# A change to a kernel

A Trainium2 kernel in raw Bass. Each change is traced through the code before it is run; then its result is given, and at the end why.

## The inputs

From the reference program:

~~~python
kernel_name = 'mk_adj_resnorm_d4_adj_r2_29c656'
~~~

The reference program's inputs, by name, type and shape:

~~~text
x: float32 [16, 512, 128]
adj: float32 [512, 512]
L0_gnn_w3_w: float32 [128, 256]
L0_gnn_w3_b: float32 [128]
L0_gnn_u3_w: float32 [128, 128]
L0_gnn_u3_b: float32 [128]
L0_gnn_w4_w: float32 [128, 256]
L0_gnn_w4_b: float32 [128]
L0_gnn_w5_w: float32 [128, 256]
L0_gnn_w5_b: float32 [128]
L0_gnn_u5_w: float32 [128, 128]
L0_gnn_u5_b: float32 [128]
L1_gnn_Theta1: float32 [640, 128]
L1_gnn_bias: float32 [128]
L2_gnn_q: float32 [128, 128]
L2_gnn_k: float32 [128, 128]
L2_gnn_v: float32 [128, 128]
L3_gnn_Ws: float32 [3, 128, 128]
L3_gnn_bias: float32 [128]
~~~

## The kernel

This version passes the check below. Parts that the changes do not touch are left out, as marked.

~~~python
from contextlib import ExitStack
import concourse.bass as bass
from concourse import mybir
F32 = mybir.dt.float32
F32R = mybir.dt.float32r
ALU = mybir.AluOpType
ACT = mybir.ActivationFunctionType
AX_X = mybir.AxisListType.X
P = 128
LANES = 4
STEPS = 5
EPS = 1e-5
STAGES = [("X0", 0)]
for step in range(STEPS):
# ... lines 15 to 66 stand in the diff
        self.j, self.period, self.begun_before = j, period, begun_before
        self.first = isinstance(period, int) and period == begun_before
    def upto(self, signal, j):
        a_batch = given(signal, J - 1)
        return self.period * a_batch + (given(signal, j) - self.begun_before * a_batch)
    def now(self, signal):
        return self.upto(signal, self.j)
    def before(self, signal):
# ... lines 75 to 101 stand in the diff
            return ctx.enter_context(nc.sbuf_tensor(name, shape, dt))
        def sem(name):
            return ctx.enter_context(nc.semaphore(name))
        def lanes(name, shape, dt=F32):
            return [sb(f"{name}{k}", shape, dt) for k in range(LANES)]
        At_f = sb("At_f", [P, C, N])
        adj_hi, adj_lo = sb("adj_hi", [P, C, N], F32R), sb("adj_lo", [P, C, N], F32R)
        adjT_hi, adjT_lo = sb("adjT_hi", [P, C, N], F32R), sb("adjT_lo", [P, C, N], F32R)
        lapT_hi, lapT_lo = sb("lapT_hi", [P, C, N], F32R), sb("lapT_lo", [P, C, N], F32R)
        ONES_W, W4, W34, W5, U3, U5H, T0, T1, T2, QK, VV, L0, L1, L2 = range(-1, 13)
        NW = 13
        w_hi, w_lo = sb("w_hi", [P, NW, P], F32R), sb("w_lo", [P, NW, P], F32R)
        ident = sb("ident", [P, P])
        ones = sb("ones", [P, P])
        cols = sb("cols", [P, 16])
# ... lines 117 to 123 left out
        x_nat = lanes("x_nat", [P, C, P])
        n_hi, n_lo = lanes("n_hi", [P, C, P], F32R), lanes("n_lo", [P, C, P], F32R)
        hT = lanes("hT", [P, N])
        t_hi, t_lo = lanes("t_hi", [P, N], F32R), lanes("t_lo", [P, N], F32R)
        m_hi, m_lo = lanes("m_hi", [P, N], F32R), lanes("m_lo", [P, N], F32R)
        q_hi, q_lo = lanes("q_hi", [P, N], F32R), lanes("q_lo", [P, N], F32R)
        r_buf, z_buf, v_buf = lanes("r_buf", [P, N]), lanes("z_buf", [P, N]), lanes("v_buf", [P, N])
        stats = lanes("stats", [P, C, 6])
        moments = lanes("moments", [P, C, 2])
        rstd = lanes("rstd", [P, 4, C])
        recip = lanes("recip", [P, C])
        bank0 = [ctx.enter_context(nc.psum_tensor(f"bank0_{k}", [P, N], F32)) for k in range(LANES)]
        bank1 = [ctx.enter_context(nc.psum_tensor(f"bank1_{k}", [P, N], F32)) for k in range(LANES)]
        sig = {s: [sem(f"{s}_{k}") for k in range(LANES)] for s in GIVEN}
        loaded = [sem(f"loaded_{k}") for k in range(LANES)]
        x_nat_free = [sem(f"x_nat_free_{k}") for k in range(LANES)]
# ... lines 140 to 149 left out
        wraw = [x_nat[k] for k in range(LANES)]
        wsum = v_buf
# ... lines 152 to 159 left out
        ws_raw = hT[0]
        v_raw = hT[1]
        @block.sync
        def _(sp):
            for c in range(C):
                sp.dma_start(A_f[c][:], adj_rows[:, c, :]).then_inc(adj_loaded, 16)
            for dst, src in [(R_W3A, w3_w[:, 0:P]), (R_W3B, w3_w[:, P:2 * P]), (R_W4A, w4_w[:, 0:P]),
                             (R_W4B, w4_w[:, P:2 * P]), (R_W5A, w5_w[:, 0:P]), (R_W5B, w5_w[:, P:2 * P]),
                             (R_U3, u3_w), (R_U5, u5_w), (R_Q, q_w), (R_K, k_w)]:
                sp.dma_start(raw(dst), src).then_inc(w_loaded, 16)
            for t in range(5):
                sp.dma_start(raw(R_TH + t), theta[t * P:(t + 1) * P, :]).then_inc(w_loaded, 16)
            sp.dma_start(ws_raw[:, 0:3 * P].rearrange("p (k o) -> p k o", k=3),
                         ws.rearrange("k f o -> f k o")).then_inc(w_loaded, 16)
            sp.dma_start(v_raw[:, 0:P], v_w).then_inc(w_loaded, 16)
            for n, b in enumerate([w3_b, w4_b, w5_b, u3_b, u5_b, bias1, bias3]):
                sp.dma_start(cols[:, n:n + 1], b.rearrange("(p a) -> p a", a=1)).then_inc(w_loaded, 16)
            for k in range(LANES):
# ... lines 178 to 184 stand in the diff
                sp.wait_ge(x_nat_free[k], 16 * GROUPS + 1)
# ... lines 186 to 195 stand in the diff
                for r in range(C):
                    mm = pe.transpose(bank0[c][:, r * P:(r + 1) * P], A_f[r][:, c * P:(c + 1) * P], ident[:])
                mm.then_inc(s_pe, 1)
            pe.wait_ge(w_loaded, W_ALL)
            pe.wait_ge(s_dve, 2)
            for n, src in enumerate([wsum[0][:, 0:P], wsum[0][:, P:2 * P], wsum[0][:, 2 * P:3 * P], raw(R_U3)]):
                mm = pe.transpose(bank1[0][:, n * P:(n + 1) * P], src, ident[:])
            mm.then_inc(s_pe, 1)
            for n, src in enumerate([raw(R_U5), raw(R_Q), raw(R_K)]):
                mm = pe.transpose(bank1[1][:, n * P:(n + 1) * P], src, ident[:])
            mm.then_inc(s_pe, 1)
            pe.wait_ge(s_dve, 3)
            pe.matmul(bank1[2][:, 0:P], wsum[1][:, 0:P], wsum[1][:, P:2 * P], start=True, stop=True).then_inc(s_pe, 1)
            pe.wait_ge(s_dve, 4)
            pe.wait_ge(s_act, 1)
            for c in range(C):
                for r in range(C):
                    mm = pe.transpose(bank0[c][:, r * P:(r + 1) * P], B_f[r][:, c * P:(c + 1) * P], ident[:])
# ... lines 214 to 220 stand in the diff
                def transposes(src):
# ... lines 222 to 325 stand in the diff
            for c in range(C):
                act.activation(adj_hi[:, c, :], A_f[c][:], ACT.Copy)
            for c in range(C):
                act.wait_ge(s_pe, c + 1)
                act.activation(At_f[:, c, :], bank0[c][:], ACT.Copy)
                mm = act.activation(adjT_hi[:, c, :], bank0[c][:], ACT.Copy)
            mm.then_inc(s_act, 1)
            act.wait_ge(s_dve, 4)
            for c in range(C):
                act.wait_ge(s_pe, 7 + c + 1)
                mm = act.activation(lapT_hi[:, c, :], bank0[c][:], ACT.Copy, scale=deg[:, 5, c:c + 1])
# ... lines 337 to 431 stand in the diff
            n_own = [0]
            def step(ins):
                n_own[0] += 1
                ins.then_inc(own, 1)
            def fence():
                dve.wait_ge(own, n_own[0])
            dve.memset(ones[:], 1.0).then_inc(s_ones, 1)
            dve.memset(eps[:], EPS)
            dve.memset(zeros[:], 0.0)
            dve.memset(neg_half[:], -0.5).then_inc(s_dve, 1)
            dve.wait_ge(w_loaded, W_ALL)
            step(dve.tensor_tensor(wsum[0][:, 0:P], raw(R_W4A), raw(R_W4B), ALU.add))
            step(dve.tensor_tensor(wsum[0][:, 3 * P:4 * P], raw(R_W3A), raw(R_W3B), ALU.add))
            fence()
            step(dve.tensor_tensor(wsum[0][:, P:2 * P], wsum[0][:, 3 * P:4 * P], wsum[0][:, 0:P], ALU.subtract))
            fence()
            dve.tensor_tensor(wsum[0][:, 2 * P:3 * P], raw(R_W5A), raw(R_W5B), ALU.add).then_inc(s_dve, 1)
            wf = [hT[2][:, 0:P], hT[2][:, P:2 * P], hT[2][:, 2 * P:3 * P], hT[2][:, 3 * P:4 * P],
                  hT[3][:, 0:P], hT[3][:, P:2 * P], hT[3][:, 2 * P:3 * P], hT[3][:, 3 * P:4 * P],
# ... lines 451 to 469 left out
            dve.tensor_copy(wsum[1][:, 0:2 * P], bank1[1][:, P:3 * P]).then_inc(s_dve, 1)
            for w, src in [(W4, bank1[0][:, 0:P]), (W34, bank1[0][:, P:2 * P]), (W5, bank1[0][:, 2 * P:3 * P]),
                           (U3, bank1[0][:, 3 * P:4 * P])]:
                step(dve.tensor_scalar(wf[w], src, 0.5, None, ALU.mult))
            step(dve.tensor_scalar(wf[U5H], bank1[1][:, 0:P], 0.25, None, ALU.mult))
            dve.wait_ge(s_pe, C + 3)
            step(dve.tensor_copy(wf[QK], bank1[2][:, 0:P]))
            fence()
            for w in range(NW):
                step(dve.tensor_copy(w_hi[:, w, :], wf[w]))
            fence()
            for w in range(NW):
                step(dve.tensor_tensor(w_lo[:, w, :], wf[w], w_hi[:, w, :].bitcast(F32), ALU.subtract))
            dve.wait_ge(s_act, 1)
            for c in range(C):
                step(dve.tensor_tensor(adj_lo[:, c, :], A_f[c][:], adj_hi[:, c, :].bitcast(F32), ALU.subtract))
                step(dve.tensor_tensor(adjT_lo[:, c, :], At_f[:, c, :], adjT_hi[:, c, :].bitcast(F32), ALU.subtract))
# ... lines 487 to 493 left out
            step(dve.scalar_tensor_tensor(deg[:, 3, :], deg[:, 0, :], 0.0, deg[:, 1, :], ALU.max, ALU.mult))
            fence()
            dve.tensor_tensor(deg[:, 0, :], deg[:, 3, :], deg[:, 2, :], ALU.add).then_inc(s_ones, 1)
            dve.wait_ge(s_const, 3)
            step(dve.tensor_tensor(deg[:, 2, :], deg[:, 4, :], deg[:, 1, :], ALU.mult))
            fence()
            step(dve.tensor_scalar(deg[:, 5, :], deg[:, 2, :], -1.0, None, ALU.mult))
            for c in range(C):
                step(dve.tensor_scalar(B_f[c][:], B_f[c][:], deg[:, 2, c:c + 1], None, ALU.mult))
            fence()
            dve.tensor_copy(deg[:, 3, :], deg[:, 5, :]).then_inc(s_dve, 1)
            for c in range(C):
                dve.wait_ge(s_pool, c + 1)
                dve.scalar_tensor_tensor(lapT_lo[:, c, :], bank0[c][:], deg[:, 5, c:c + 1],
# ... lines 508 to 556 stand in the diff
                    if kind == "VT":
                        for c in range(C):
                            mm = dve.scalar_tensor_tensor(x_nat[k][:, c, :], bank0[k][:, c * P:(c + 1) * P],
                                                          recip[k][:, c:c + 1], x_nat[k][:, c, :],
                                                          ALU.mult, ALU.add)
                    elif kind == "TL":
                        mm = dve.scalar_tensor_tensor(x_nat[k][:].rearrange("p c d -> p (c d)"), b0, 0.5,
                                                      x_in[k][:].rearrange("p c d -> p (c d)"), ALU.mult, ALU.add)
# ... lines 565 to 611 stand in the diff
            pool.affine_select(out=ident[:], in_=ones[:], compare_op=ALU.is_equal, fill=0.0, base=0,
                               pattern=[[-1, P]], channel_multiplier=1).then_inc(s_const, 1)
            pool.wait_ge(adj_loaded, 16 * C)
            for c in range(C):
                mm = pool.affine_select(out=B_f[c][:], in_=A_f[c][:], compare_op=ALU.not_equal, fill=0.0,
                                        base=c * P, pattern=[[-1, N]], channel_multiplier=1)
            mm.then_inc(s_const, 1)
# ... lines 619 to 652 stand in the diff
                            .then_inc(sig["e_sum"][k], 1)
                    else:
# ... lines 655 to 661 stand in the diff
def kernel(**inputs):
    import numpy as _np
    import concourse.bacc as _bacc
    from concourse import mybir as _mybir
    from concourse.bass_utils import run_bass_kernel_spmd as _run
    nc = _bacc.Bacc("TRN2", target_bir_lowering=False, num_devices=1)
    arrays, args = {}, []
    for name in _INS:
        a = _np.ascontiguousarray(inputs[name])
        arrays[f"in_{name}"] = a
        args.append(nc.dram_tensor(f"in_{name}", a.shape, _mybir.dt.from_np(a.dtype), kind="ExternalInput").ap())
    shape = _np.asarray(inputs['x']).shape
    args.append(nc.dram_tensor("out_0", shape, _mybir.dt.float32, kind="ExternalOutput").ap())
    resnorm_gnn(nc, *args)
    r = _run(nc, [arrays], core_ids=[0])
    return r.results[0]["out_0"]
~~~

## The check

Each version is built for the chip and then run in the instruction-level simulator with its race detector on. The run must end, and the outputs must be finite and agree with the reference within bounds. A version can fail by a data race, a semaphore race, a deadlock, NaN or inf, wrong values, a read of memory that it has not written, or a refusal by the build. The simulator fills memory that was never written with NaN and refuses most reads of bytes that still belong to an earlier tile. The race detector takes semaphore waits and drains, with what follows from them, as order. Queue order serves between TensorE's matmuls and transposes, except in the row-tile case below; on another engine it does not order a compute instruction's write after an earlier compute instruction's read, whatever the distance. It also counts as data races, when nothing orders them, two engines on one PSUM bank and 32-partition quadrant, reads included; two matmuls from different row tiles of one tiling mode into one bank and quadrant; and two Pool instructions in which different Q7 cores both read or both write the same 16 partitions, the cores being counted from each operand's start partition. A wait on an engine's compute instruction covers its earlier compute instructions. Most reads of SBUF or PSUM bytes last written under another tensor's name are refused, padding included.

## Change 1, to the kernel above

~~~diff
--- before.py
+++ after.py
@@ -15,52 +15,159 @@
     STAGES += [("A", 0), ("R", 0), ("U", 0), ("T", 0) if step < STEPS - 1 else ("TL", 0)]
 STAGES += [("XA", 1), ("Y", 1), ("YT", 1), ("Z", 1), ("ZT", 1)]
 STAGES += [("X2", 2), ("G", 2), ("S", 0), ("S", 1), ("S", 2), ("S", 3), ("O", 2), ("V", 2), ("VT", 2)]
-STAGES += [("XA", 3), ("Y", 3), ("YT", 3), ("Z", 3), ("ZT", 3)]
+STAGES += [("XA", 3), ("Y", 3), ("YT", 3), ("Z", 3), ("ZT3", 3)]
 J = len(STAGES)
-NORMS = [("TL", 0), ("ZT", 1), ("VT", 2), ("ZT", 3)]
-GIVEN = {
-    "bank0": ["X0", "R", "U", "T", "TL", "XA", "Y", "YT", "ZT", "X2", "S", "O", "VT"],
-    "bank1": ["A", "U", "XA", "Z", "G", "O", "V"],
-    "m_hi": ["A", "XA", "S", "O"],
-    "t_hi": ["X0", "T", "XA", "X2"],
-    "n_hi": ["X0", "T", "TL", "YT", ("ZT", 1), "VT"],
-    "q_hi": ["R", "G"],
-    "r_tanh": ["R", "S"],
-    "s_exp": ["S"],
-    "z_tanh": ["U"],
-    "v_tanh": ["U"],
-    "hT_copied": ["X0", "Y", "Z", "V"],
-    "normed": NORMS,
-    "m_lo": ["A", "XA", "S", "O"],
-    "t_lo": ["X0", "T", "XA", "X2"],
-    "n_lo": ["X0", "T", "TL", "YT", ("ZT", 1), "VT"],
-    "q_lo": ["R", "G"],
-    "rh": ["R"],
-    "h_kept": ["U"],
-    "v_taken": ["U"],
-    "h_new": ["U"],
-    "masked": ["S"],
-    "recip": ["O"],
-    "summed": NORMS,
-    "stats": NORMS,
-    "moments": NORMS,
-    "var_eps": NORMS,
-    "neg_mean": NORMS,
-    "rstd": NORMS,
-    "shift": NORMS,
-    "e_sum": ["S"],
+W = 3 * 0.216
+NORM = [
+    ("norm summed", "dve", 0.60, "summed", "bank0"),
+    ("norm stats", "dve", 0.81, "stats", "summed"),
+    ("norm moments", "dve", 0.45, "moments", "stats"),
+    ("norm var_eps", "pool", 0.15, "var_eps", "moments"),
+    ("norm neg_mean", "pool", 0.15, "neg_mean", "moments"),
+    ("norm rstd", "pool", 1.00, "rstd", "var_eps"),
+    ("norm shift", "pool", 0.15, "shift", "neg_mean rstd"),
+    ("norm normed", "act", 1.55, "normed", "shift"),
+]
+NORM_SPLIT = [
+    ("norm n_hi", "act", 0.52, "n_hi", "normed"),
+    ("norm n_lo", "pool", 1.23, "n_lo", "n_hi"),
+]
+OPS = {
+    "X0": [("X0 turn", "pe", 0.43, "bank0", "summed"),
+           ("X0 n_hi", "act", 0.52, "n_hi", ""),
+           ("X0 t_hi", "act", 0.48, "t_hi", "bank0"),
+           ("X0 hT", "act", 0.48, "hT_copied", "bank0"),
+           ("X0 n_lo", "dve", 0.60, "n_lo", "n_hi"),
+           ("X0 t_lo", "dve", 0.60, "t_lo", "t_hi hT_copied")],
+    "A": [("A hi", "pe", 8 * 0.216, None, "n_hi"),
+          ("A lo", "pe", 4 * 0.216, "bank1", "n_lo"),
+          ("A m_hi", "act", 0.48, "m_hi", "bank1"),
+          ("A m_lo", "dve", 0.60, "m_lo", "m_hi")],
+    "R": [("R u3", "pe", W, None, "t_hi t_lo"),
+          ("R w4", "pe", W, "bank0", "m_hi m_lo"),
+          ("R w5", "pe", W, None, "m_lo"),
+          ("R r_tanh", "act", 0.48, "r_tanh", "bank0"),
+          ("R rh", "dve", 0.60, "rh", "r_tanh"),
+          ("R q_hi", "act", 0.52, "q_hi", "rh"),
+          ("R q_lo", "dve", 0.60, "q_lo", "q_hi")],
+    "U": [("U w34", "pe", W, "bank0", "r_tanh"),
+          ("U z_tanh", "act", 0.48, "z_tanh", "bank0"),
+          ("U u5", "pe", W, "bank1", "q_lo"),
+          ("U h_kept", "dve", 0.60, "h_kept", "z_tanh q_lo"),
+          ("U v_tanh", "act", 0.48, "v_tanh", "bank1"),
+          ("U v_taken", "dve", 0.60, "v_taken", "v_tanh h_kept"),
+          ("U h_new", "dve", 0.60, "h_new", "v_taken")],
+    "T": [("T turn", "pe", 0.43, "bank0", "h_new"),
+          ("T n_hi", "act", 0.48, "n_hi", "bank0"),
+          ("T n_lo", "dve", 0.60, "n_lo", "n_hi"),
+          ("T t_hi", "act", 0.52, "t_hi", "h_new"),
+          ("T t_lo", "pool", 1.23, "t_lo", "t_hi")],
+    "TL": [("T turn", "pe", 0.43, "bank0", "h_new")] + NORM + NORM_SPLIT,
+    "XA": [("X turn", "pe", 0.43, "bank0", "normed"),
+           ("X t_hi", "act", 0.48, "t_hi", "bank0"),
+           ("X t_lo", "dve", 0.60, "t_lo", "t_hi"),
+           ("XA hi", "pe", 8 * 0.216, None, "n_hi"),
+           ("XA lo", "pe", 4 * 0.216, "bank1", "n_lo"),
+           ("XA m_hi", "act", 0.48, "m_hi", "bank1"),
+           ("XA m_lo", "dve", 0.60, "m_lo", "m_hi")],
+    "Y": [("Y t", "pe", W, None, "t_lo"),
+          ("Y m", "pe", W, "bank0", "m_lo"),
+          ("Y hT", "act", 0.48, "hT_copied", "bank0")],
+    "YT": [("Y turn", "pe", 0.43, "bank0", "hT_copied"),
+           ("YT x", "pe", W, None, "t_lo"),
+           ("YT n_hi", "act", 0.48, "n_hi", "bank0"),
+           ("YT n_lo", "dve", 0.60, "n_lo", "n_hi")],
+    "Z": [("Z hi", "pe", 8 * 0.216, None, "n_hi"),
+          ("Z lo", "pe", 4 * 0.216, "bank1", "n_lo"),
+          ("Z hT", "act", 0.48, "hT_copied", "bank1")],
+    "ZT": [("Z turn", "pe", 0.43, "bank0", "hT_copied")] + NORM + NORM_SPLIT,
+    "ZT3": [("Z turn", "pe", 0.43, "bank0", "hT_copied")] + NORM + [("ZT store", "act", 0.06, None, "normed")],
+    "X2": [("X turn", "pe", 0.43, "bank0", "normed"),
+           ("X t_hi", "act", 0.48, "t_hi", "bank0"),
+           ("X t_lo", "dve", 0.60, "t_lo", "t_hi")],
+    "G": [("G qk", "pe", W, "bank1", "t_lo"),
+          ("G q_hi", "act", 0.48, "q_hi", "bank1"),
+          ("G q_lo", "dve", 0.60, "q_lo", "q_hi")],
+    "S": [("S scores", "pe", W, "bank0", "q_lo"),
+          ("S r_tanh", "act", 0.48, "r_tanh", "bank0 e_sum"),
+          ("S s_exp", "act", 0.52, "s_exp", "r_tanh"),
+          ("S masked", "dve", 0.60, "masked", "s_exp"),
+          ("S m_hi", "act", 0.52, "m_hi", "masked"),
+          ("S m_lo", "dve", 0.60, "m_lo", "m_hi"),
+          ("S e_sum", "pool", 1.23, "e_sum", "masked"),
+          ("S sum hi", "pe", 2 * 0.216, None, "m_hi n_lo"),
+          ("S sum lo", "pe", 0.216, "bank1", "m_lo")],
+    "O": [("O sums", "pe", 0.86, "bank0", "e_sum"),
+          ("O m_hi", "act", 0.48, "m_hi", "bank1"),
+          ("O m_lo", "dve", 0.60, "m_lo", "m_hi"),
+          ("O recip", "dve", 0.10, "recip", "bank0")],
+    "V": [("V v", "pe", W, "bank1", "m_lo"),
+          ("V hT", "act", 0.48, "hT_copied", "bank1")],
+    "VT": [("V turn", "pe", 0.43, "bank0", "hT_copied")] + NORM + NORM_SPLIT,
 }
+GIVEN = {op[3]: {kind for kind in OPS for o in OPS[kind] if o[3] == op[3]}
+         for ops in OPS.values() for op in ops if op[3]}
+NORMS = 4
 def given(signal, j):
-    return sum(1 for s in STAGES[:max(j + 1, 0)] if s in GIVEN[signal] or s[0] in GIVEN[signal])
-LATER = {
-    "X0 t_lo": 1, "A m_lo": 1, "R rh": 1, "R q_lo": 2, "U h_kept": 1, "U v_taken": 1, "U h_new": 2, "T n_lo": 1,
-    "norm summed": 1, "norm stats": 1, "norm moments": 1, "XA t_lo": 1, "XA m_lo": 1, "X2 t_lo": 1,
-    "YT n_lo": 1, "G q_lo": 1, "S masked": 1, "S m_lo": 2, "O m_lo": 1, "O recip": 1,
-    "R q_hi": 1, "norm normed": 2, "norm n_hi": 2, "S m_hi": 1, "ZT store": 3,
-    "norm rstd": 1, "norm n_lo": 3, "S e_sum": 1, "X0 n_lo": 1,
-}
-ORDER = (0, 2, 1, 3)
-OFFSET = (0, 1, J // 2, J // 2 + 1)
+    return sum(1 for kind, _ in STAGES[:max(j + 1, 0)] if kind in GIVEN[signal])
+OFFSET = (0.0, 3.0, 6.0, 9.0)
+HOP = 0.21
+def timetable(batches=6):
+    ops = [(op, j) for j, (kind, _) in enumerate(STAGES) for op in OPS[kind]]
+    n = len(ops)
+    after = [[] for _ in ops]
+    waits = [0] * n
+    last, pe = {}, None
+    for i, ((name, engine, us, gives, needs), j) in enumerate(ops):
+        before = {last[x]: HOP for x in needs.split() if x in last}
+        if engine == "pe":
+            if pe is not None:
+                before.setdefault(pe, 0.0)
+            pe = i
+        for d, hop in before.items():
+            after[d].append((i, hop))
+        waits[i] = len(before)
+        if gives:
+            last[gives] = i
+    way = [0.0] * n
+    for i in reversed(range(n)):
+        way[i] = ops[i][0][2] + max([way[d] + hop for d, hop in after[i]], default=0.0)
+    ready = {e: {} for e in ("pe", "act", "dve", "pool")}
+    free = dict.fromkeys(ready, 0.0)
+    todo, at, left, begun = {}, {}, {}, {}
+    def begin(lane, batch, t):
+        left[lane] = n
+        for i in range(n):
+            todo[lane, i] = waits[i]
+            at[lane, i] = t
+            if not waits[i]:
+                ready[ops[i][0][1]][lane, batch, i] = t
+    for lane in range(LANES):
+        begin(lane, 0, OFFSET[lane])
+    for _ in range(LANES * batches * n):
+        t, _, e, key = min((round(max(free[e], t), 6), round(OFFSET[key[0]] + (key[1] + 1) * 240.0 - way[key[2]], 6),
+                            e, key) for e in ready for key, t in ready[e].items())
+        del ready[e][key]
+        lane, batch, i = key
+        begun[key] = t
+        free[e] = t + ops[i][0][2]
+        for d, hop in after[i]:
+            at[lane, d] = max(at[lane, d], free[e] + hop)
+            todo[lane, d] -= 1
+            if not todo[lane, d]:
+                ready[ops[d][0][1]][lane, batch, d] = at[lane, d]
+        left[lane] -= 1
+        if not left[lane] and batch + 1 < batches:
+            begin(lane, batch + 1, free[e])
+    b = batches - 2
+    start = min(begun[lane, b, i] for lane in range(LANES) for i in range(n))
+    period = min(begun[lane, b + 1, i] for lane in range(LANES) for i in range(n)) - start
+    order = {e: [] for e in ready}
+    for lane in range(LANES):
+        for i, (op, j) in enumerate(ops):
+            t = begun[lane, b, i] - start
+            order[op[1]].append((t % period, i, lane, op[0], j, int(t >= period)))
+    return {e: [(name, j, lane, before) for _, _, lane, name, j, before in sorted(order[e])] for e in order}
 FIRST, MIDDLE, LAST = range(3)
 class At:
     def __init__(self, j, period, begun_before):
@@ -75,27 +182,22 @@
         return self.upto(signal, self.j - 1)
     def batches(self, each, more):
         return self.period * each + (more - self.begun_before * each)
-def turns(first, last, period, which, lags, emit):
-    for n in range(first * LANES, last * LANES):
-        for part in lags:
-            slot, lane = (n - part) // LANES, ORDER[(n - part) % LANES]
-            begun_before = slot < OFFSET[lane]
-            if which == (FIRST if begun_before else LAST):
-                continue
-            j = slot - OFFSET[lane] + (J if begun_before else 0)
-            kind, layer = STAGES[j]
-            emit(kind, layer, part, lane, At(j, period, begun_before))
-def schedule(engine, groups, lags, emit):
-    turns(0, J, 0, FIRST, lags, emit)
+def run_period(order, period, which, emit):
+    for op, j, lane, begun_before in order:
+        if which != (FIRST if begun_before else LAST):
+            emit(op, *STAGES[j], lane, At(j, period, begun_before))
+def schedule(engine, groups, order, emit):
+    run_period(order, 0, FIRST, emit)
     with engine.Fori(1, groups) as period:
-        turns(0, J, period, MIDDLE, lags, emit)
-    turns(0, max(OFFSET) + 1, groups, LAST, lags, emit)
+        run_period(order, period, MIDDLE, emit)
+    run_period(order, groups, LAST, emit)
 def resnorm_gnn(nc, x, adj, w3_w, w3_b, u3_w, u3_b, w4_w, w4_b, w5_w, w5_b, u5_w, u5_b,
                 theta, bias1, q_w, k_w, v_w, ws, bias3, out):
     B, N, D = x.shape
     assert D == P and N % P == 0 and B % LANES == 0
     C = N // P
     GROUPS = B // LANES
+    order = timetable()
     SCORE = 1.0 / (8.0 * float(D) ** 0.5)
     with ExitStack() as ctx:
         def sb(name, shape, dt=F32):
@@ -178,7 +280,7 @@
                 sp.dma_start(x_in[k][:], x_rows[k]).then_inc(loaded[k], 16)
             with sp.Fori(0, GROUPS - 1) as g:
                 for k in range(LANES):
-                    sp.wait_ge(sig["summed"][k], g * len(NORMS) + 1)
+                    sp.wait_ge(sig["summed"][k], g * NORMS + 1)
                     src = x_rows[bass.ds(g * LANES + (k + LANES), 1)].rearrange("a p c d -> (a p) c d")
                     sp.dma_start(x_in[k][:], src).then_inc(loaded[k], 16)
             for k in range(LANES):
@@ -186,10 +288,10 @@
         W_ALL = 16 * (10 + 5 + 2 + 7)
         @block.tensor
         def _(pe):
-            def three(dst, st_hi, st_lo, mv_hi, mv_lo, start, stop):
-                pe.matmul(dst, st_hi, mv_hi, start=start, stop=False)
-                pe.matmul(dst, st_hi, mv_lo, start=False, stop=False)
-                return pe.matmul(dst, st_lo, mv_hi, start=False, stop=stop)
+            def three(dst, st_hi, st_lo, mv_hi, mv_lo, start, stop, shared=False):
+                pe.matmul(dst, st_hi, mv_hi, start=start, stop=False, skip_group_check=shared)
+                pe.matmul(dst, st_hi, mv_lo, start=False, stop=False, skip_group_check=shared)
+                return pe.matmul(dst, st_lo, mv_hi, start=False, stop=stop, skip_group_check=shared)
             pe.wait_ge(s_const, 1)
             pe.wait_ge(adj_loaded, 16 * C)
             for c in range(C):
@@ -214,7 +316,7 @@
                 mm.then_inc(s_pe, 1)
             pe.wait_ge(s_dve, 4 + C)
             pe.wait_ge(s_act, 2)
-            def emit(kind, layer, part, k, at):
+            def emit(op, kind, layer, k, at):
                 def need(signal):
                     pe.wait_ge(sig[signal][k], at.before(signal))
                 b0, b1 = bank0[k][:], bank1[k][:]
@@ -222,104 +324,107 @@
                     for c in range(C):
                         mm = pe.transpose(bank0[k][:, c * P:(c + 1) * P], src(c), ident[:])
                     mm.then_inc(sig["bank0"][k], 1)
-                def over_rows(dst, mv_hi, mv_lo, start):
+                def rows_hi(dst, mv_hi, mv_lo, start):
                     need("n_hi")
                     for c in range(C):
                         pe.matmul(dst, n_hi[k][:, c, :], mv_hi[:, c, :], start=start and c == 0, stop=False)
                         pe.matmul(dst, n_hi[k][:, c, :], mv_lo[:, c, :], start=False, stop=False)
+                def rows_lo(dst, mv_hi):
                     need("n_lo")
                     for c in range(C):
                         mm = pe.matmul(dst, n_lo[k][:, c, :], mv_hi[:, c, :], start=False, stop=(c == C - 1))
-                    return mm
-                def weight(dst, w, mv_hi, mv_lo, start, stop):
-                    return three(dst, w_hi[:, w, :], w_lo[:, w, :], mv_hi[k][:], mv_lo[k][:], start, stop)
-                if kind == "X0":
+                    mm.then_inc(sig["bank1"][k], 1)
+                def weight(dst, w, mv_hi, mv_lo, start, stop, shared=False):
+                    return three(dst, w_hi[:, w, :], w_lo[:, w, :], mv_hi[k][:], mv_lo[k][:], start, stop, shared)
+                mix_hi, mix_lo = (adj_hi, adj_lo) if layer == 1 else (lapT_hi, lapT_lo)
+                if op == "X0 turn":
                     if not at.first:
                         need("summed")
                     pe.wait_ge(loaded[k], at.batches(16, 16))
                     transposes(lambda c: x_in[k][:, c, :])
-                elif kind == "A":
-                    over_rows(b1, adjT_hi, adjT_lo, True).then_inc(sig["bank1"][k], 1)
-                elif kind == "R":
+                if op == "A hi":
+                    if at.j == 1:
+                        need("t_lo")
+                    rows_hi(b1, adjT_hi, adjT_lo, True)
+                if op == "A lo":
+                    rows_lo(b1, adjT_hi)
+                if op == "R u3":
                     need("t_hi")
                     need("t_lo")
                     weight(b0, U3, t_hi, t_lo, True, False)
+                if op == "R w4":
                     need("m_hi")
                     need("m_lo")
                     weight(b0, W4, m_hi, m_lo, False, True).then_inc(sig["bank0"][k], 1)
+                if op == "R w5":
                     weight(b1, W5, m_hi, m_lo, True, False)
-                elif kind == "U":
+                if op == "U w34":
                     need("r_tanh")
-                    pe.matmul(b0, w_hi[:, W34, :], m_hi[k][:], start=False, stop=False, skip_group_check=True)
-                    pe.matmul(b0, w_hi[:, W34, :], m_lo[k][:], start=False, stop=False, skip_group_check=True)
-                    pe.matmul(b0, w_lo[:, W34, :], m_hi[k][:], start=False, stop=True, skip_group_check=True)\
-                        .then_inc(sig["bank0"][k], 1)
+                    weight(b0, W34, m_hi, m_lo, False, True, shared=True).then_inc(sig["bank0"][k], 1)
+                if op == "U u5":
                     need("q_hi")
                     need("q_lo")
                     weight(b1, U5H, q_hi, q_lo, False, True).then_inc(sig["bank1"][k], 1)
-                elif kind in ("T", "TL"):
+                if op == "T turn":
                     need("h_new")
                     transposes(lambda c: hT[k][:, c * P:(c + 1) * P])
-                elif kind == "XA":
-                    mv_hi, mv_lo = (adj_hi, adj_lo) if layer == 1 else (lapT_hi, lapT_lo)
+                if op == "X turn":
                     need("normed")
                     transposes(lambda c: x_nat[k][:, c, :])
-                    over_rows(b1, mv_hi, mv_lo, True).then_inc(sig["bank1"][k], 1)
-                elif kind == "Y":
+                if op == "XA hi":
+                    rows_hi(b1, mix_hi, mix_lo, True)
+                if op == "XA lo":
+                    rows_lo(b1, mix_hi)
+                if op == "Y t":
                     need("t_hi")
                     need("t_lo")
                     weight(b0, T1 if layer == 1 else L1, t_hi, t_lo, True, False)
+                if op == "Y m":
                     need("m_hi")
                     need("m_lo")
                     weight(b0, T2 if layer == 1 else L2, m_hi, m_lo, False, True).then_inc(sig["bank0"][k], 1)
-                elif kind == "YT":
+                if op in ("Y turn", "Z turn", "V turn"):
                     need("hT_copied")
                     transposes(lambda c: hT[k][:, c * P:(c + 1) * P])
+                if op == "YT x":
                     weight(b1, T0 if layer == 1 else L0, t_hi, t_lo, True, False)
-                elif kind == "Z":
-                    mv_hi, mv_lo = (adj_hi, adj_lo) if layer == 1 else (lapT_hi, lapT_lo)
-                    over_rows(b1, mv_hi, mv_lo, False).then_inc(sig["bank1"][k], 1)
-                elif kind in ("ZT", "VT"):
-                    need("hT_copied")
-                    transposes(lambda c: hT[k][:, c * P:(c + 1) * P])
-                elif kind == "X2":
-                    need("normed")
-                    transposes(lambda c: x_nat[k][:, c, :])
-                elif kind == "G":
+                if op == "Z hi":
+                    rows_hi(b1, mix_hi, mix_lo, False)
+                if op == "Z lo":
+                    rows_lo(b1, mix_hi)
+                if op == "G qk":
                     need("t_hi")
                     need("t_lo")
                     weight(b1, QK, t_hi, t_lo, True, True).then_inc(sig["bank1"][k], 1)
-                if kind in ("S", "O"):
-                    c = layer if kind == "S" else C
-                    if c > 0:
-                        need("m_hi")
-                        if c == 1:
-                            need("n_hi")
-                            need("n_lo")
-                        pe.matmul(b1, n_hi[k][:, c - 1, :], m_hi[k][:], start=(c == 1), stop=False)
-                        pe.matmul(b1, n_lo[k][:, c - 1, :], m_hi[k][:], start=False, stop=False)
-                        need("m_lo")
-                        mm = pe.matmul(b1, n_hi[k][:, c - 1, :], m_lo[k][:], start=False, stop=(c == C))
-                        if c == C:
-                            mm.then_inc(sig["bank1"][k], 1)
-                    if c < C:
-                        if c == 0:
-                            need("q_hi")
-                            need("q_lo")
-                        s = slice(c * P, (c + 1) * P)
-                        three(b0, t_hi[k][:, s], t_lo[k][:, s], q_hi[k][:], q_lo[k][:], True, True)\
-                            .then_inc(sig["bank0"][k], 1)
-                    else:
-                        need("e_sum")
-                        for r in range(C):
-                            mm = pe.matmul(bank0[k][:, 2 * r:2 * r + 2], v_buf[k][:, r * P:(r + 1) * P],
-                                           ones[:, 0:2], start=True, stop=True)
-                        mm.then_inc(sig["bank0"][k], 1)
-                if kind == "V":
+                if op == "S scores":
+                    if layer == 0:
+                        need("q_hi")
+                        need("q_lo")
+                    s = slice(layer * P, (layer + 1) * P)
+                    three(b0, t_hi[k][:, s], t_lo[k][:, s], q_hi[k][:], q_lo[k][:], True, True)\
+                        .then_inc(sig["bank0"][k], 1)
+                if op == "S sum hi":
+                    pe.wait_ge(sig["m_hi"][k], at.now("m_hi"))
+                    if layer == 0:
+                        need("n_hi")
+                        need("n_lo")
+                    pe.matmul(b1, n_hi[k][:, layer, :], m_hi[k][:], start=(layer == 0), stop=False)
+                    pe.matmul(b1, n_lo[k][:, layer, :], m_hi[k][:], start=False, stop=False)
+                if op == "S sum lo":
+                    pe.wait_ge(sig["m_lo"][k], at.now("m_lo"))
+                    pe.matmul(b1, n_hi[k][:, layer, :], m_lo[k][:], start=False, stop=(layer == C - 1))\
+                        .then_inc(sig["bank1"][k], 1)
+                if op == "O sums":
+                    need("e_sum")
+                    for r in range(C):
+                        mm = pe.matmul(bank0[k][:, 2 * r:2 * r + 2], v_buf[k][:, r * P:(r + 1) * P],
+                                       ones[:, 0:2], start=True, stop=True)
+                    mm.then_inc(sig["bank0"][k], 1)
+                if op == "V v":
                     need("m_hi")
                     need("m_lo")
                     weight(b1, VV, m_hi, m_lo, True, True).then_inc(sig["bank1"][k], 1)
-            schedule(pe, GROUPS, (0,), emit)
+            schedule(pe, GROUPS, order["pe"], emit)
         @block.scalar
         def _(act):
             act.wait_ge(adj_loaded, 16 * C)
@@ -337,95 +442,95 @@
                 mm.then_inc(s_pool, 1)
             act.wait_ge(s_dve, 4)
             act.activation(cols[:, 8:9], cols[:, 0:1], ACT.Exp).then_inc(s_act, 1)
-            def emit(kind, layer, part, k, at):
+            def emit(op, kind, layer, k, at):
                 def wait(signal):
                     act.wait_ge(sig[signal][k], at.now(signal))
                 def copy(signal, dst, src):
                     act.activation(dst, src, ACT.Copy).then_inc(sig[signal][k], 1)
-                def due(name):
-                    return LATER.get(name, 0) == part
                 b0, b1 = bank0[k][:], bank1[k][:]
-                if kind == "X0" and due("X0 copies"):
+                if op == "X0 n_hi":
                     act.wait_ge(loaded[k], at.batches(16, 16))
                     act.activation(n_hi[k][:], x_in[k][:], ACT.Copy, scale=2.0).then_inc(sig["n_hi"][k], 1)
+                if op == "X0 t_hi":
+                    wait("bank0")
+                    act.activation(t_hi[k][:], b0, ACT.Copy, scale=2.0).then_inc(sig["t_hi"][k], 1)
+                if op == "X0 hT":
                     wait("bank0")
                     act.activation(hT[k][:], b0, ACT.Copy, scale=2.0).then_inc(sig["hT_copied"][k], 1)
-                    act.activation(t_hi[k][:], b0, ACT.Copy, scale=2.0).then_inc(sig["t_hi"][k], 1)
-                if kind == "A" and due("A m_hi"):
+                if op == "A m_hi":
                     wait("bank1")
                     copy("m_hi", m_hi[k][:], b1)
-                if kind == "R" and due("R r_tanh"):
+                if op == "R r_tanh":
                     wait("bank0")
                     act.activation(r_buf[k][:], b0, ACT.Tanh, bias=bias[:, BR:BR + 1], scale=0.5)\
                         .then_inc(sig["r_tanh"][k], 1)
-                if kind == "R" and due("R q_hi"):
+                if op == "R q_hi":
                     wait("rh")
                     copy("q_hi", q_hi[k][:], r_buf[k][:])
-                if kind == "U" and due("U z_tanh"):
+                if op == "U z_tanh":
                     wait("bank0")
                     act.activation(z_buf[k][:], b0, ACT.Tanh, bias=bias[:, BZ:BZ + 1], scale=0.5)\
                         .then_inc(sig["z_tanh"][k], 1)
-                if kind == "U" and due("U v_tanh"):
+                if op == "U v_tanh":
                     wait("bank1")
                     act.activation(v_buf[k][:], b1, ACT.Tanh, bias=bias[:, BV:BV + 1]).then_inc(sig["v_tanh"][k], 1)
-                if kind == "T" and due("T n_hi"):
+                if op == "T n_hi":
                     wait("bank0")
                     copy("n_hi", n_hi[k][:], b0)
-                if kind == "T" and due("T t_hi"):
+                if op == "T t_hi":
                     wait("h_new")
                     copy("t_hi", t_hi[k][:], hT[k][:])
-                norm = kind in ("TL", "ZT", "VT")
-                if norm and due("norm normed"):
+                if op == "norm normed":
                     wait("shift")
                     for c in range(C):
                         mm = act.activation(x_nat[k][:, c, :], x_nat[k][:, c, :], ACT.Identity,
                                             bias=rstd[k][:, 3, c:c + 1], scale=rstd[k][:, 2, c:c + 1])
                     mm.then_inc(sig["normed"][k], 1)
-                if norm and layer < 3 and due("norm n_hi"):
+                if op == "norm n_hi":
                     wait("normed")
                     copy("n_hi", n_hi[k][:], x_nat[k][:])
-                if kind == "ZT" and layer == 3 and due("ZT store"):
+                if op == "ZT store":
                     wait("normed")
                     dst = out_rows[bass.ds(at.batches(LANES, k), 1)].rearrange("a p c d -> (a p) c d")
                     act.dma_start(dst, x_nat[k][:]).then_inc(x_nat_free[k], 16)
-                if kind in ("XA", "X2") and due("X t_hi"):
+                if op == "X t_hi":
                     wait("bank0")
                     copy("t_hi", t_hi[k][:], b0)
-                if kind == "XA" and due("XA m_hi"):
+                if op == "XA m_hi":
                     wait("bank1")
                     copy("m_hi", m_hi[k][:], b1)
-                if kind == "Y" and due("Y hT"):
+                if op == "Y hT":
                     wait("bank0")
                     copy("hT_copied", hT[k][:], b0)
-                if kind == "YT" and due("YT n_hi"):
+                if op == "YT n_hi":
                     wait("bank0")
                     copy("n_hi", n_hi[k][:], b0)
-                if kind == "Z" and due("Z hT"):
+                if op == "Z hT":
                     wait("bank1")
                     act.activation(hT[k][:], b1, ACT.Relu if layer == 1 else ACT.Identity,
                                    bias=cols[:, 5:6] if layer == 1 else cols[:, 6:7])\
                         .then_inc(sig["hT_copied"][k], 1)
-                if kind == "G" and due("G q_hi"):
+                if op == "G q_hi":
                     wait("bank1")
                     copy("q_hi", q_hi[k][:], b1)
-                if kind == "S" and due("S m_hi"):
+                if op == "S m_hi":
                     wait("masked")
                     copy("m_hi", m_hi[k][:], r_buf[k][:])
-                if kind == "S" and due("S r_tanh"):
+                if op == "S r_tanh":
                     if layer > 0:
                         act.wait_ge(sig["e_sum"][k], at.before("e_sum"))
                     wait("bank0")
                     act.activation(r_buf[k][:], b0, ACT.Tanh, scale=SCORE).then_inc(sig["r_tanh"][k], 1)
-                if kind == "S" and due("S s_exp"):
+                if op == "S s_exp":
                     wait("r_tanh")
                     act.activation(r_buf[k][:], r_buf[k][:], ACT.Exp, scale=8.0).then_inc(sig["s_exp"][k], 1)
-                if kind == "O" and due("O m_hi"):
+                if op == "O m_hi":
                     wait("bank1")
                     copy("m_hi", m_hi[k][:], b1)
-                if kind == "V" and due("V hT"):
+                if op == "V hT":
                     wait("bank1")
                     copy("hT_copied", hT[k][:], b1)
-            schedule(act, GROUPS, (0, 1, 2, 3), emit)
+            schedule(act, GROUPS, order["act"], emit)
         @block.vector
         def _(dve):
             own = sem("own_dve")
@@ -508,49 +613,47 @@
                                          lapT_hi[:, c, :].bitcast(F32), ALU.mult, ALU.subtract).then_inc(s_dve, 1)
             for k in range(LANES):
                 dve.tensor_copy(recip[k][:, 0:1], deg[:, 5, 0:1]).then_inc(x_nat_free[k], 1)
-            def emit(kind, layer, part, k, at):
+            def emit(op, kind, layer, k, at):
                 def wait(signal):
                     dve.wait_ge(sig[signal][k], at.now(signal))
                 def low(signal, dst, src, hi):
                     dve.tensor_tensor(dst, src, hi.bitcast(F32), ALU.subtract).then_inc(sig[signal][k], 1)
-                def due(name):
-                    return LATER.get(name, 0) == part
                 b0, b1 = bank0[k][:], bank1[k][:]
-                if kind == "X0" and due("X0 t_lo"):
+                if op == "X0 t_lo":
                     wait("t_hi")
+                    wait("hT_copied")
                     low("t_lo", t_lo[k][:], hT[k][:], t_hi[k][:])
-                if kind == "X0" and due("X0 n_lo"):
+                if op == "X0 n_lo":
                     wait("n_hi")
                     dve.scalar_tensor_tensor(n_lo[k][:], x_in[k][:], 2.0, n_hi[k][:].bitcast(F32),
                                              ALU.mult, ALU.subtract).then_inc(sig["n_lo"][k], 1)
-                if kind == "A" and due("A m_lo"):
+                if op == "A m_lo":
                     wait("m_hi")
                     low("m_lo", m_lo[k][:], b1, m_hi[k][:])
-                if kind == "R" and due("R q_lo"):
+                if op == "R q_lo":
                     wait("q_hi")
                     low("q_lo", q_lo[k][:], r_buf[k][:], q_hi[k][:])
-                if kind == "R" and due("R rh"):
+                if op == "R rh":
                     wait("r_tanh")
                     dve.scalar_tensor_tensor(r_buf[k][:], r_buf[k][:], 1.0, hT[k][:], ALU.add, ALU.mult)\
                         .then_inc(sig["rh"][k], 1)
-                if kind == "U" and due("U h_new"):
+                if op == "U h_new":
                     wait("v_taken")
                     dve.scalar_tensor_tensor(hT[k][:], r_buf[k][:], -0.5, v_buf[k][:], ALU.mult, ALU.add)\
                         .then_inc(sig["h_new"][k], 1)
-                if kind == "U" and due("U h_kept"):
+                if op == "U h_kept":
                     dve.wait_ge(sig["q_lo"][k], at.before("q_lo"))
                     wait("z_tanh")
                     dve.scalar_tensor_tensor(r_buf[k][:], z_buf[k][:], 1.0, hT[k][:], ALU.subtract, ALU.mult)\
                         .then_inc(sig["h_kept"][k], 1)
-                if kind == "U" and due("U v_taken"):
+                if op == "U v_taken":
                     wait("v_tanh")
                     dve.scalar_tensor_tensor(v_buf[k][:], z_buf[k][:], 1.0, v_buf[k][:], ALU.add, ALU.mult)\
                         .then_inc(sig["v_taken"][k], 1)
-                if kind == "T" and due("T n_lo"):
+                if op == "T n_lo":
                     wait("n_hi")
                     low("n_lo", n_lo[k][:], b0, n_hi[k][:])
-                norm = kind in ("TL", "ZT", "VT")
-                if norm and due("norm summed"):
+                if op == "norm summed":
                     if kind == "TL":
                         dve.wait_ge(x_nat_free[k], at.batches(16, 1))
                     wait("bank0")
@@ -565,47 +668,44 @@
                     else:
                         mm = dve.tensor_tensor(x_nat[k][:], b0.rearrange("p (c d) -> p c d", c=C), x_nat[k][:], ALU.add)
                     mm.then_inc(sig["summed"][k], 1)
-                if norm and due("norm stats"):
+                if op == "norm stats":
                     wait("summed")
                     for c in range(C):
                         mm = dve.bn_stats(stats[k][:, c, :], x_nat[k][:, c, :])
                     mm.then_inc(sig["stats"][k], 1)
-                if norm and due("norm moments"):
+                if op == "norm moments":
                     wait("stats")
                     dve.tensor_copy(recip[k][:, 0:1], stats[k][:, 0, 1:2])
                     for c in range(C):
                         mm = dve.bn_aggr(moments[k][:, c, :], stats[k][:, c, :])
                     mm.then_inc(sig["moments"][k], 1)
-                if kind == "XA" and due("XA t_lo"):
+                if op == "X t_lo":
                     wait("t_hi")
                     low("t_lo", t_lo[k][:], b0, t_hi[k][:])
-                if kind == "XA" and due("XA m_lo"):
+                if op == "XA m_lo":
                     wait("m_hi")
                     low("m_lo", m_lo[k][:], b1, m_hi[k][:])
-                if kind == "X2" and due("X2 t_lo"):
-                    wait("t_hi")
-                    low("t_lo", t_lo[k][:], b0, t_hi[k][:])
-                if kind == "YT" and due("YT n_lo"):
+                if op == "YT n_lo":
                     wait("n_hi")
                     low("n_lo", n_lo[k][:], b0, n_hi[k][:])
-                if kind == "G" and due("G q_lo"):
+                if op == "G q_lo":
                     wait("q_hi")
                     low("q_lo", q_lo[k][:], b1, q_hi[k][:])
-                if kind == "S" and due("S masked"):
+                if op == "S masked":
                     wait("s_exp")
                     dve.tensor_tensor(r_buf[k][:], r_buf[k][:], At_f[:, layer, :], ALU.mult)\
                         .then_inc(sig["masked"][k], 1)
-                if kind == "S" and due("S m_lo"):
+                if op == "S m_lo":
                     wait("m_hi")
                     low("m_lo", m_lo[k][:], r_buf[k][:], m_hi[k][:])
-                if kind == "O" and due("O m_lo"):
+                if op == "O m_lo":
                     wait("m_hi")
                     low("m_lo", m_lo[k][:], b1, m_hi[k][:])
-                if kind == "O" and due("O recip"):
+                if op == "O recip":
                     wait("bank0")
                     dve.reciprocal(recip[k][:], bank0[k][:, 0:2 * C].rearrange("p (c t) -> p c t", t=2)[:, :, 0])\
                         .then_inc(sig["recip"][k], 1)
-            schedule(dve, GROUPS, (0, 1, 2, 3), emit)
+            schedule(dve, GROUPS, order["dve"], emit)
         @block.gpsimd
         def _(pool):
             pool.wait_ge(s_ones, 1)
@@ -619,34 +719,35 @@
             pool.wait_ge(s_dve, 1)
             pool.wait_ge(s_ones, 2)
             pool.tensor_tensor(deg[:, 4, :], deg[:, 0, :], neg_half[:], ALU.pow).then_inc(s_const, 1)
-            def emit(kind, layer, part, k, at):
+            def emit(op, kind, layer, k, at):
                 def wait(signal):
                     pool.wait_ge(sig[signal][k], at.now(signal))
-                def due(name):
-                    return LATER.get(name, 0) == part
                 def low(signal, dst, src, hi):
                     pool.tensor_tensor(dst, src, hi.bitcast(F32), ALU.subtract).then_inc(sig[signal][k], 1)
-                if kind == "T" and due("T t_lo"):
+                if op == "T t_lo":
                     wait("t_hi")
                     low("t_lo", t_lo[k][:], hT[k][:], t_hi[k][:])
-                norm = kind in ("TL", "ZT", "VT")
-                if norm and due("norm rstd"):
+                if op == "norm var_eps":
                     wait("moments")
                     pool.tensor_tensor(rstd[k][:, 0, :], moments[k][:, :, 1], eps[:], ALU.add)\
                         .then_inc(sig["var_eps"][k], 1)
+                if op == "norm neg_mean":
+                    wait("moments")
                     pool.tensor_tensor(rstd[k][:, 1, :], zeros[:, 0:C], moments[k][:, :, 0], ALU.subtract)\
                         .then_inc(sig["neg_mean"][k], 1)
+                if op == "norm rstd":
                     wait("var_eps")
                     pool.tensor_tensor(rstd[k][:, 2, :], rstd[k][:, 0, :], neg_half[:], ALU.pow)\
                         .then_inc(sig["rstd"][k], 1)
+                if op == "norm shift":
                     wait("neg_mean")
                     wait("rstd")
                     pool.tensor_tensor(rstd[k][:, 3, :], rstd[k][:, 1, :], rstd[k][:, 2, :], ALU.mult)\
                         .then_inc(sig["shift"][k], 1)
-                if norm and layer < 3 and due("norm n_lo"):
+                if op == "norm n_lo":
                     wait("n_hi")
                     low("n_lo", n_lo[k][:], x_nat[k][:], n_hi[k][:])
-                if kind == "S" and due("S e_sum"):
+                if op == "S e_sum":
                     wait("masked")
                     if layer == 0:
                         pool.tensor_tensor(v_buf[k][:], r_buf[k][:], zeros[:], ALU.add)\
@@ -655,7 +756,7 @@
                         pool.wait_ge(sig["e_sum"][k], at.before("e_sum"))
                         pool.tensor_tensor(v_buf[k][:], v_buf[k][:], r_buf[k][:], ALU.add)\
                             .then_inc(sig["e_sum"][k], 1)
-            schedule(pool, GROUPS, (0, 1, 2, 3), emit)
+            schedule(pool, GROUPS, order["pool"], emit)
 _INS = ['x', 'adj', 'L0_gnn_w3_w', 'L0_gnn_w3_b', 'L0_gnn_u3_w', 'L0_gnn_u3_b', 'L0_gnn_w4_w', 'L0_gnn_w4_b',
         'L0_gnn_w5_w', 'L0_gnn_w5_b', 'L0_gnn_u5_w', 'L0_gnn_u5_b', 'L1_gnn_Theta1', 'L1_gnn_bias',
         'L2_gnn_q', 'L2_gnn_k', 'L2_gnn_v', 'L3_gnn_Ws', 'L3_gnn_bias']
~~~

### Trace

1. Hunks in order.
 - Stage table: the last stage becomes `ZT3`. `OPS` lists operations with engine, duration, given signal and needs. `GIVEN` is derived from it, `NORMS = 4`, and `timetable()` builds one order per engine.
 - `turns` becomes `run_period`, still FIRST, MIDDLE and LAST.
 - SP: `g * NORMS + 1`. PE: `three` gains `shared`, `over_rows` splits into `rows_hi` and `rows_lo`, and the S sums split and signal bank1 in every S stage.
 - ACT: X0 writes t_hi before hT. DVE: X0 t_lo gains a wait on hT_copied. Pool: the norm operations are emitted one by one.

2. Do the semaphore counts still hold? `given` counts stages whose kind is in `GIVEN[signal]`, so a kind must give a signal at most once per stage. R gives bank0 once (w4) and U once (w34). XA gives bank0 and bank1 once each. TL, ZT, VT and ZT3 each give the norm signals, which makes four per batch, matching `NORMS = 4`. n_hi comes from X0, T, TL, YT, ZT and VT, without ZT3, and `norm n_hi` is absent from ZT3. The derived table has 30 signals over 4 lanes, as before.

3. bank1 around S and O. Formerly only O gave bank1; now S gives it four times and O not at all. `O m_hi` waits `at.now("bank1")` at j of O, which counts all four S increments, the last being on `S sum lo` of layer 3. `V v` adds one. PE reads the current layer's m_hi under `at.now("m_hi")`, and `given` includes this S. The values agree.

4. Loop ends. FIRST with period 0 skips operations marked 1, MIDDLE runs 1 to GROUPS-1, and LAST skips those marked 0 with period GROUPS. For an operation marked 1, `upto` in period 1 gives a_batch + given - a_batch, which is batch 0's value. `at.first` is true only for batch 0. Each operation runs GROUPS times.

5. Can the generated orders deadlock? Inside a batch each order follows simulated start times that respect `needs`. PE operations of a lane are chained, so their lane order is fixed. One actual wait is not in `needs`: `if at.j == 1: need("t_lo")` before A hi. X0 t_lo needs X0 turn, which precedes A hi on PE, then two ACT copies. A cycle could come from DVE placing before t_lo an operation fed by a PE operation after A hi. A hi alone lasts 1.73 us, and its chain to a further DVE operation is longer than the about 1.8 us to t_lo. Unlikely, though exact times are not worked out here.

6. Across batches, a lane begins a batch only when its previous one has ended. The wrap by `t % period` assumes a steady period. X0 turn waits for `summed` of ZT3, which comes several microseconds before the lane's end (stats, moments, rstd, normed). A small drift therefore leaves that wait behind its producer.

7. Does the S overlap race on r_buf? `S r_tanh` of layer 1 overwrites r_buf, read by ACT m_hi, DVE m_lo and Pool e_sum. It waits `e_sum` before and bank0 of scores(1). On PE, scores(1) follows `S sum lo`(0), which waits m_lo, and m_lo waited m_hi. All three readers are ordered. m_hi of layer 1 waits masked, which descends from scores(1), behind both sums of layer 0.

8. GNN step. R u3 overwrites bank0 after A lo, which waited n_lo, the last DVE read. R w5 starts bank1 after R w4 waited m_lo. U w34 adds to bank0 after r_tanh, without a start flag, so by the Trainium skill's PSUM page it accumulates where bits are set. h_kept overwrites r_buf after q_lo. v_taken follows h_kept in the DVE order through its `needs`, and h_new waits v_taken, which covers h_kept.

9. X0. ACT reads bank0 twice, and DVE t_lo reads hT and t_hi, not bank0, so the bank has no second reader. hT now comes after t_hi; `wait("hT_copied")` closes that RAW. X0 n_hi overwrites what Z hi read; the lane's earlier ACT wait in Z hT on bank1 from Z lo puts that read behind.

10. Chebyshev stages. Y t overwrites bank0 after t_lo. YT x starts bank1 after Y m waited m_lo. Z hi accumulates with start False. Z turn writes bank0 after Z lo waited n_lo, the DVE read of bank0. G qk takes bank1 after Z hT was waited on. These close.

11. O recip. DVE `reciprocal` reads bank0 and writes recip; no printed line waits on the recip signal. V turn then writes bank0 after `need("hT_copied")`, whose chain is V hT, V v, O m_lo. Is recip behind O m_lo on DVE? If recip stands first, the wait on m_lo covers it. If m_lo stands first, nothing in this lane orders the read before V turn, and the skill's PSUM page makes a simultaneous same-bank access an error.

12. Which order? m_lo is ready about 0.21 + 0.48 + 0.21 = 0.90 us after the last sum, and recip at 0.86 + 0.21 = 1.07, without queueing. In S, four lanes ask ACT for about 4 × 1.52 us per layer, so O m_hi is often late and recip can come first. Otherwise V v, V hT and V turn take about another 1.5 us or more after m_lo, during which ACT or PE normally waits on a later DVE result of another lane (`masked`, `m_lo`), and that covers recip. The old order also put m_lo before recip in one part and relied on such waits. This is probable, not proved: the timetable's numbers decide it.

13. Norm chain. var_eps and neg_mean each wait moments, rstd waits var_eps, and shift waits both. rstd rows are rewritten only after PE waited `normed`, or for TL after `x_nat_free`. x_nat is rewritten at VT after S sum hi needed n_lo, Pool's last read.

14. Weighing. No certain fault appears. The riskiest access is V turn's write of bank0 against the reciprocal's read, closed by `need("hT_copied")` only with recip first or other lanes' waits. Drift in the timetable is a smaller risk. The forecast is a pass, with a data race as the main alternative.

Verdict before the run: it passes the check (chance of passing: 62 in 100).

### Result

The version failed with a data race.

~~~text
PsumBankConflict: PSUM bank conflict (core 0): PE WRITE(bank0_0) and the earlier DVE READ(bank0_0) both use PSUM bank 0, partitions 0-31, and nothing orders them: the earlier instruction is DVE instruction #358 and engine PE is only synchronized with DVE instructions through #357.
Prior Instruction I-5437 : DVE Reciprocal wait:S[bank0_0]>=26 out=[dt.float32@recip0_set:[[4, 128], [1, 4]]] in=[dt.float32@bank0_0_set:[[512, 128], [2, 4]]]  update:S[recip_0]++1
Current Instruction I-1432 :  PE Matmult wait:S[hT_copied_0]>=4 out=[dt.float32@bank0_0_set:[[512, 128], [1, 128]]] in=[dt.float32@ident_set:[[128, 128], [1, 128]], dt.float32@hT0_set:[[512, 128], [1, 128]]] start_tensor_calc=True stop_tensor_calc=True is_transpose=True tile_size=(128, 128) tile_position=(0, 0) 
~~~

## Trying a fix

Steps 11 and 12 found this. PE waits for `hT_copied_0` at 4, which covers DVE through #357, while the `Reciprocal` reading `bank0_0` is #358. The generated order put `O m_lo` ahead of `O recip`. No entry in `OPS` needs `recip` and no line waits on its signal, so neither `V turn` nor the timetable holds it back.

~~~diff
--- before.py
+++ after.py
@@ -104,5 +104,5 @@
     "V": [("V v", "pe", W, "bank1", "m_lo"),
           ("V hT", "act", 0.48, "hT_copied", "bank1")],
-    "VT": [("V turn", "pe", 0.43, "bank0", "hT_copied")] + NORM + NORM_SPLIT,
+    "VT": [("V turn", "pe", 0.43, "bank0", "hT_copied recip")] + NORM + NORM_SPLIT,
 }
 GIVEN = {op[3]: {kind for kind in OPS for o in OPS[kind] if o[3] == op[3]}
@@ -385,4 +385,6 @@
                     weight(b0, T2 if layer == 1 else L2, m_hi, m_lo, False, True).then_inc(sig["bank0"][k], 1)
                 if op in ("Y turn", "Z turn", "V turn"):
+                    if op == "V turn":
+                        need("recip")
                     need("hT_copied")
                     transposes(lambda c: hT[k][:, c * P:(c + 1) * P])
~~~

`at.before("recip")` counts this batch's O stage, so the bank0 write follows the DVE read. The VT `norm summed`, which reads `recip`, is then ordered too through its bank0 wait. The matching entry in `OPS` makes the timetable place `O recip` before `V turn`, so the new wait should not deadlock. It shifts the generated orders, which might expose another access that only incidental waits of other lanes had covered; the other printed chains appear closed. Chance of passing: 82 in 100.

The patched version passed the check.

The run confirms that the reciprocal's read of bank0 is now ordered before `V turn`, with no deadlock or second fault in the check; the version was not run on a chip. This cures the fault: `need("recip")` adds the missing order, and gives up only the chance of `V turn` starting before `O recip` ends. The wait was not tested without the matching entry in `OPS`, so the entry's necessity is not proven.

## Why change 1 failed

The rule that decides the case is in the check's text and on the Trainium skill's PSUM page: two engines on one bank and 32-partition quadrant need an order, even when one only reads. Before the change nothing in the lane's own chain gave it either. The fixed slots put `V turn` two slots after O, so waits for other lanes likely covered the reciprocal. On a chip nothing forbids the collision or a spoilt reciprocal, but `V v` and `V hT` stand between, so actual overlap is uncertain.

The trace in hindsight. Step 11 found the exact pair and said "no printed line waits on the recip signal". Step 12 then let it go with "PE normally waits on a later DVE result of another lane", naming two signals but no line or place in the order, and step 14 called the access "closed by `need("hT_copied")` only with recip first or other lanes' waits". Those are conditions, not a closing line. Step 12's own figures, 0.90 us for `O m_lo` against 1.07 us for `O recip`, put the reciprocal second, the unsafe order.

Step 12 also left the timetable's placing open. The printed `needs` of `V turn`, only "hT_copied", showed that `timetable()` does not hold it behind the reciprocal.

The trace did not follow the reciprocal's output to its reader, `norm summed` of VT, which reads `recip` with no wait on its signal. The patched version orders that read through the bank0 wait.

Step 5's "One actual wait is not in `needs`" undercounts: the waits on `loaded` (X0 turn, X0 n_hi) and on `x_nat_free` (norm summed of TL) are not in `needs` either, though they play no part in this failure.

To carry over. When a change replaces a fixed interleaving of lanes with a computed one, list each signal that is given but never waited on, and find what orders its operation before its result is read or the PSUM bank that it reads is written again, such as a wait on that signal, or on a later compute instruction of the same engine. A wait made for another lane can serve too, but only while the computed order places it between the two, so it must be found in that order; otherwise add a wait in the lane's own chain.
